# A change to a kernel

A Trainium2 kernel in raw Bass. Each change is traced through the code before it is run; then its result is given, and at the end why.

## The inputs

From the reference program:

~~~python
kernel_name = 'mk_adaln_ffn_d1_seqx_r4_dd4f9b'
_drawn_inputs = setup_inputs
def setup_inputs(seed: int=0):
    np.random.seed(seed)
    _w = jnp.asarray
    def _rec_inputs():
        import jax
        import jax.numpy as jnp
        _rk = jax.random.key(seed)
        x = -0.000125 + 0.9999 * jax.random.normal(jax.random.fold_in(_rk, 1), (8, 256, 1024), jnp.float32)
        _lenS = 256 - jax.random.randint(jax.random.fold_in(_rk, 7), (8,), 0, max(1, 256 // 4) + 1, jnp.int32)
        _lenS2 = 256 - jax.random.randint(jax.random.fold_in(_rk, 8), (8,), 0, max(1, 256 // 4) + 1, jnp.int32)
        itok_B_3_7 = jax.random.randint(jax.random.fold_in(_rk, 11), (8,), 3, 8, jnp.int32)
        return (x, itok_B_3_7)
    x, itok_B_3_7 = _rec_inputs()
    def _L0_cond_setup():
        import jax, jax.numpy as jnp
        import numpy as np
        MAX_LORAS, OUT, IN = (8, 1024, 1024)
        B, S = (4, 512)
        key = jax.random.key(seed)
        k1, k2, k3 = jax.random.split(key, 3)
        x = jax.random.normal(k1, (B, S, IN), dtype=jnp.float32)
        weight = jax.random.normal(k2, (MAX_LORAS, OUT, IN), dtype=jnp.float32) * 0.02
        adapter_ids = jax.random.randint(k3, (B,), 0, MAX_LORAS, dtype=jnp.int32)
        return {'x': x, 'weight': weight, 'adapter_ids': adapter_ids}
    _L0_cond_all = _L0_cond_setup()
    _L0_cond_in = {k: v for k, v in _L0_cond_all.items() if k in ('weight',)}
    del _L0_cond_all
    def _L0_ffn_setup():
        import jax, jax.numpy as jnp
        import numpy as np
        D_IN = 1024
        D_OUT = 1024
        RANK = 16
        NUM_EXPERTS = 8
        TOP_K = 2
        SCALING = 32.0 / RANK
        key = jax.random.key(seed)
        ks = jax.random.split(key, 6)
        x = jax.random.normal(ks[0], (4, 512, D_IN), dtype=jnp.float32)
        W_base = jax.random.normal(ks[1], (D_OUT, D_IN), dtype=jnp.float32) * (1.0 / np.sqrt(D_IN))
        b_base = jax.random.normal(ks[2], (D_OUT,), dtype=jnp.float32) * 0.01
        W_router = jax.random.normal(ks[3], (NUM_EXPERTS, D_IN), dtype=jnp.float32) * 0.01
        A_stack = jax.random.uniform(ks[4], (NUM_EXPERTS, RANK, D_IN), dtype=jnp.float32, minval=-1.0, maxval=1.0) * (1.0 / np.sqrt(D_IN))
        B_stack = jax.random.normal(ks[5], (NUM_EXPERTS, D_OUT, RANK), dtype=jnp.float32) * 0.02
        return {'x': x, 'W_base': W_base, 'b_base': b_base, 'W_router': W_router, 'A_stack': A_stack, 'B_stack': B_stack}
    _L0_ffn_all = _L0_ffn_setup()
    _L0_ffn_in = {k: v for k, v in _L0_ffn_all.items() if k in ('W_base', 'b_base', 'W_router', 'A_stack', 'B_stack')}
    del _L0_ffn_all
    return {'x': x, 'itok_B_3_7': itok_B_3_7, 'L0_cond_weight': _L0_cond_in['weight'], 'L0_ffn_W_base': _L0_ffn_in['W_base'], 'L0_ffn_b_base': _L0_ffn_in['b_base'], 'L0_ffn_W_router': _L0_ffn_in['W_router'], 'L0_ffn_A_stack': _L0_ffn_in['A_stack'], 'L0_ffn_B_stack': _L0_ffn_in['B_stack']}
def setup_inputs(seed=0):
    import zlib
    import numpy as np
    out = dict(_drawn_inputs(seed))
    spreads = {}
    factors = {'L0_ffn_b_base': 6.611}
    for name, (base, spread) in spreads.items():
        noise = np.random.default_rng([zlib.crc32(name.encode()), seed]).standard_normal(out[name].shape)
        drawn = base * np.exp(spread * noise) if base else spread * noise
        out[name] = jnp.asarray(drawn.astype(out[name].dtype))
    for name, factor in factors.items():
        out[name] = (out[name] * factor).astype(out[name].dtype)
    return out
~~~

## The kernel

This version passes the check below. Parts that the changes do not touch are left out, as marked.

~~~python
from contextlib import ExitStack
import concourse.bass as bass
import numpy as np
from concourse import mybir
from concourse.alu_op_type import AluOpType as ALU
F32 = mybir.dt.float32
F32R = mybir.dt.float32r
ACT = mybir.ActivationFunctionType
AX = mybir.AxisListType
P = 128
SEQS, TOK, D = 8, 256, 1024
KT = D // P
HT = KT // 2
EXPERTS, RANK = 8, 16
SCALING = 32.0 / RANK
PAIRS = SEQS // 2
PTOK = 2 * TOK
NQ = PTOK // P
GROUPS = 2
GSEQS = SEQS // GROUPS
SLOT = D
RAW = 6
WSLOTS = 4
OUTS = 12
HI, LO = 0, 1
CG = 4
NR = P // CG
C_ALL = EXPERTS * EXPERTS
P1, P2, P5, P6, P7, P4, P3 = range(7)
PRODUCTS = 7
R0, R1, R2 = 0, 2, 4
S_FROM = {P1: R0, P2: R1, P5: R1, P6: R1, P7: R0, P4: R2, P3: R1}
QUARTERS = [("A11", R0, (0, 0)), ("A12", R1, (0, 1)), ("A21", R2, (1, 0)), ("A22", R1, (1, 1)),
            ("A22b", R2, (1, 1)), ("A12b", R0, (0, 1))]
STARTS = 4
START = [("x", 0, 0), ("x", 0, 1), ("w", 0, 0), ("w", 0, 1), ("w", 0, 2), ("w", 0, 3)]
X0, X1, W0, W1 = range(STARTS)
ACT_MOVES = [(X0, 0, 4), (X1, 0, 4)]
SP_MOVES = [(W0, 0, 4), (W0, 4, 8), (W1, 0, 4), (W1, 4, 8)]
HI_PIECES = [(X0, 0, 2), (X0, 2, 4), (X1, 0, 2), (X1, 2, 4), (W0, 0, 2), (W0, 2, 4), (W0, 4, 8), (W1, 0, 4),
             (W1, 4, 8)]
LO_PIECES = [(X0, 0, 2), (X0, 2, 4), (X1, 0, 2), (X1, 2, 4), (W0, 0, 4), (W0, 4, 8), (W1, 0, 4), (W1, 4, 8)]
START_STEPS = [(0, 0, 8), (1, 0, 4), (1, 4, 8)]
WARM, WARM_N = 26, 2 * P
INNER = [(P1, "t1"), ("Y", "Y"), (P6, "t2"), (P5, "C22"), (P7, "t3"), (P3, "C12"), (P4, "C21")]
INNER_TILES = [(j, m) for j, _ in INNER for m in range(HT if j == "Y" else HT // 2)]
INNER_W = {P1: (0, 0), P2: (0, 1), P4: (1, 1)}
INNER_X = {P1: (0, 0), P2: (1, 0), P3: (1, 1)}
U_SUMS, V_SUMS = (P5, P6, P7, P3), (P5, P6, P7, P4)
U_PLACE = (P1, P2, P6, P5, P7, P3, P4)
def inner(g, j, m):
    return g * len(INNER_TILES) + INNER_TILES.index((j, m)) + 1
RESIDENT = {(0, 5): [("a", 0, 0)], (2, 5): [("b", 0, 0)]}
def step_ring(s, t):
    last = s % GSEQS == GSEQS - 1
# ... lines 56 to 76 left out
def slot_of(s, t):
    return (t + 2 * (s // GSEQS)) % WSLOTS
def pair_of(g, j):
    return (2 * j + 2 * g) % WSLOTS
def base_splits(g):
    def s(j):
        return [("S", g, (j, 0)), ("S", g, (j, 1))]
    def t(j):
        return [("T", g, (j, 0)), ("T", g, (j, 1))]
    n = GSEQS * (g + 1)
    last = g == GROUPS - 1
    return {"window": s(P2) + t(P2), P1: t(P5), P2: s(P5) + t(P6), P5: s(P6) + t(P7), P6: s(P7) + t(P4),
            P7: s(P4),
            P4: [("U", g, P1), ("U", g, P2)] + ([] if last else [("x", n, 0), ("x", n, 1)]) +
                [("V", g, P6), ("U", g, P6), ("V", g, P5), ("U", g, P5), ("V", g, P7)],
            P3: [("U", g, P7), ("U", g, P3), ("U", g, P4), ("V", g, P4)] +
                ([] if last else [("w", n, 0), ("w", n, 1), ("w", n, 2), ("w", n, 3)])}
def split_order():
    order = START[STARTS:]
    for g in range(GROUPS):
        for s in range(GSEQS * g, GSEQS * (g + 1)):
            for t in range(KT):
                order += step_splits(s, t)
        stages = base_splits(g)
        for stage in ("window", P1, P2, P5, P6, P7, P4, P3):
            order += stages[stage]
    return order
SPLIT = {key: n + 1 for n, key in enumerate(split_order())}
def sum_order():
    order = [("bd", 0, 0)]
    for g in range(GROUPS):
        for kind, j in (("T", P5), ("S", P5), ("T", P6), ("S", P6), ("T", P7), ("S", P7), ("T", P4), ("S", P3)):
            order += [(kind, g, (j, 0)), (kind, g, (j, 1))]
        order += [("V", g, P5), ("V", g, P6), ("U", g, P5), ("U", g, P6), ("V", g, P7), ("V", g, P4), ("U", g, P7),
                  ("U", g, P3)]
    return order
SUM = {key: n + 1 for n, key in enumerate(sum_order())}
def load_order():
# ... lines 115 to 124 left out
        for key in ring:
# ... lines 126 to 129 left out
LOADS = load_order()
LANDED = {}
for _n, (_key, _slot) in enumerate(LOADS):
    LANDED[_key] = (_slot, 16 * sum(q == _slot for _, q in LOADS[:_n + 1]))
def piece_count(pieces, i, k):
    return next(n + 1 for n, (j, a, b) in enumerate(pieces) if j == i and a <= k < b)
def tile_steps(i):
    return KT if START[i][0] == "w" else HT
FIRSTS = [(c, m) for c in ("t1", "t2", "t3", "C21") for m in range(HT)]
PASSES = [(c, m) for c in ("C11", "C22") for m in range(HT)]
def firsted(g, c, m):
    return g * len(FIRSTS) + FIRSTS.index((c, m)) + 1
def passed(g, c, m):
    return g * len(PASSES) + PASSES.index((c, m)) + 1
def with_residual(g, c, m):
    return 16 * (2 * g + (2 if c == "C21" else 1) if OUT_SLOT[c] + m < HT else g + 1)
def made(g, j, m):
    return g * (PRODUCTS - 1) * HT + j * HT + m + 1
OUT_SLOT = {"t1": 0, "C11": 0, "t2": 4, "C12": 4, "t3": 8, "C22": 8, "C21": 0}
OUT_HALF = {"t1": (0, 0), "C11": (0, 0), "t2": (0, 1), "C12": (0, 1), "t3": (1, 1), "C22": (1, 1), "C21": (1, 0)}
def build(nc, x, ids, w_cond, w_base, w_router, lora_a, lora_b, bias, consts, out):
    with ExitStack() as ctx:
        def sb(name, shape, dt=F32):
            return ctx.enter_context(nc.sbuf_tensor(name, shape, dt))
        def psum(name):
            return ctx.enter_context(nc.psum_tensor(name, [P, 512], F32))
        def sem(name):
            return ctx.enter_context(nc.semaphore(name))
        raw = sb("raw", [P, RAW, SLOT])
        x_hl = sb("x_hl", [P, 2, KT, 2, TOK], F32R)
        wc_hl = sb("wc_hl", [P, WSLOTS, 2, KT, P], F32R)
        xp = sb("xp", [P, 2, KT, PTOK])
        xc_hl = sb("xc_hl", [P, KT, 2, PTOK], F32R)
        a_hl = sb("a_hl", [P, 2, KT, P], F32R)
        b_hl = sb("b_hl", [P, 2, KT + HT, P], F32R)
        out_sb = sb("out_sb", [P, OUTS, PTOK])
# ... lines 166 to 185 left out
        before = const_sb[:].rearrange("p (e j) -> p e j", e=EXPERTS)
        bank_x = [psum(f"bank_x{m}") for m in range(HT)]
        bank_y = [psum(f"bank_y{m}") for m in range(HT)]
# ... lines 189 to 193 left out
        raw_in = [sem(f"raw_in{i}") for i in range(RAW)]
# ... lines 195 to 199 left out
        lo_done = sem("lo_done")
        summed = sem("summed")
# ... lines 202 to 216 left out
        product_done = sem("product_done")
        first_done = sem("first_done")
        pass_done = sem("pass_done")
        res_in = [sem(f"res_in{i}") for i in range(OUTS)]
        stored = [sem(f"stored{i}") for i in range(OUTS)]
        inner_done = sem("inner_done")
        inner_pass = sem("inner_pass")
        end_stored = [sem(f"end_stored{n}") for n in range(6)]
        block = ctx.enter_context(nc.Block())
        GATE_STEPS = 14
# ... lines 227 to 233 left out
        def t_plain(j):
            if j == P2:
                return xp[:, 0, HT:KT]
            return xp[:, 1, 0:HT] if j == P7 else xp[:, 0, 0:HT]
        def half(v, h):
            n = v.shape[1] // 2
            return v[:, h * n:(h + 1) * n]
        def w_quarter(r, c):
            return raw[:, R1 + r].rearrange("p (m k n) -> p m k n", m=2, k=HT)[:, :, 2 * c:2 * c + 2]
        def x_quarter(r, c):
            return xp[:, 1, HT + 2 * r:HT + 2 * r + 2, c * TOK:(c + 1) * TOK]
        def u_plain(j):
            if j in INNER_W:
                return w_quarter(*INNER_W[j])
            return xp[:, 0, HT:KT].rearrange("p k n -> p (k n)") \
                .rearrange("p (q m k n) -> p q m k n", q=4, m=2, k=2)[:, U_SUMS.index(j)]
        def v_plain(j):
            return xp[:, 1, 0:HT].rearrange("p k n -> p (k n)") \
                .rearrange("p (q k n) -> p q k n", q=4, k=2)[:, V_SUMS.index(j)]
        def u_split(g, j, hl):
            q = U_PLACE.index(j)
            if q < 4:
                v = wc_hl[:, pair_of(g, P3) + q // 2, hl, q % 2 * HT:(q % 2 + 1) * HT]
            else:
                v = xc_hl[:, 0:HT].rearrange("p k h n -> p (k h n)") \
                    .rearrange("p (q h i n) -> p q h i n", q=4, h=2, i=HT)[:, q - 4, hl]
            return v.rearrange("p (m k) n -> p m k n", m=2)
        def v_split(j, hl):
            if j in INNER_X:
                r, c = INNER_X[j]
                return xc_hl[:, HT + 2 * r:HT + 2 * r + 2, hl, c * TOK:(c + 1) * TOK]
            return x_hl[:, 1].rearrange("p k h n -> p (k h n)") \
                .rearrange("p (q h k n) -> p q h k n", q=4, h=2, k=2)[:, V_SUMS.index(j), hl]
        def split_dst(key, hl):
            kind, i, j = key
            if kind in ("U", "V"):
                return u_split(i, j, hl) if kind == "U" else v_split(j, hl)
            if kind == "w":
                return wc_hl[:, slot_of(i, j), hl]
            if kind == "x":
                return x_hl[:, i % 2, HT * j:HT * (j + 1), hl, :]
            if kind == "S":
                return wc_hl[:, pair_of(i, j[0]) + j[1], hl]
            if kind == "T":
                return half(t_buffer(j[0]), j[1])[:, :, hl]
            if kind == "a":
                return a_hl[:, hl]
            return b_hl[:, hl, 0:KT] if kind == "b" else b_hl[:, hl, KT:]
        def split_src(key):
            kind, i, j = key
            if kind in ("U", "V"):
                return u_plain(j) if kind == "U" else v_plain(j)
            if kind == "T":
                return half(t_plain(j[0]), j[1])
            if kind == "S":
                slot = S_FROM[j[0]] + j[1]
            else:
                slot = LANDED[("b", 0, 0) if kind == "bd" else key][0]
            v = raw[:, slot].rearrange("p (k n) -> p k n", n=TOK if kind == "x" else P)
            return v[:, 0:HT] if kind == "bd" else v
# ... lines 294 to 303 left out
        def _(sp):
# ... lines 305 to 346 left out
            for n, (j, i, m, a, b) in enumerate(ends):
                sp.wait_ge(inner_pass, inner(g, j, i))
                nc.sync.dma_start(out[2 * g + 1, m, :, a:b], out_sb[:, o + m, a:b]).then_inc(end_stored[n], 16)
            for o in range(OUTS):
                in_c12 = OUT_SLOT["C12"] <= o < OUT_SLOT["C12"] + HT
                sp.wait_ge(stored[o], 16 * (2 * GROUPS if o < HT else GROUPS - 1 if in_c12 else GROUPS))
            for s in end_stored:
                sp.wait_ge(s, 16)
        @block.gpsimd
        def _(pool):
            nc.gpsimd.memset(gate_pad[:], 0.0).then_inc(gate_clear, 1)
            pool.wait_ge(cond_done, 3)
            nc.gpsimd.dma_start(wr_sb[:], w_router).then_inc(wr_in, 16)
            nc.gpsimd.dma_start(const_sb[:], consts).then_inc(consts_in, 16)
            nc.gpsimd.dma_start(bias_sb[:], bias).then_inc(bias_in, 16)
            def residual(g, c, m):
                pool.wait_ge(first_done, firsted(g, c, m))
                oh, n = OUT_HALF[c]
                p = 2 * g + n
                src = x[2 * p:2 * p + 2, oh, :, m * TOK:(m + 1) * TOK].rearrange("b p n -> p b n")
                o = OUT_SLOT[c] + m
                nc.gpsimd.dma_start(out_sb[:, o].rearrange("p (b n) -> p b n", b=2), src, accum_op=ALU.add) \
                    .then_inc(res_in[o], 16)
            def store(g, c, m):
                oh, n = OUT_HALF[c]
                o = OUT_SLOT[c] + m
                if c == "C12":
                    pool.wait_ge(inner_pass, inner(g, P3, m) if m < 2 else inner(g, P4, m - 2))
                elif c == "C21":
                    pool.wait_ge(res_in[o], with_residual(g, c, m))
                else:
                    pool.wait_ge(pass_done, passed(g, c, m))
# ... lines 379 to 408 left out
        def _(act):
            def hi(key):
                kind, i, j = key
                if key in SUM:
                    act.wait_ge(summed, SUM[key])
                elif kind == "S":
                    name = {P1: "A11", P2: "A12", P4: "A22b"}[j[0]]
                    slot, landed = LANDED[name, i, j[1]]
                    act.wait_ge(raw_in[slot], landed)
                elif kind == "U":
                    act.wait_ge(summed, SUM["S", i, (P3, 1)])
                elif kind != "T":
                    slot, landed = LANDED[key]
                    act.wait_ge(raw_in[slot], landed)
                if kind == "S" and j[0] >= P5:
                    act.wait_ge(product_done, made(i, j[0] - 2, 2 * j[1] + 1))
                if kind == "T" and j[0] in (P6, P7, P4):
                    act.wait_ge(product_done, made(i, {P6: P1, P7: P2, P4: P5}[j[0]], HT - 1))
                if kind == "U":
                    q = U_PLACE.index(j)
                    act.wait_ge(product_done, made(i, P7, q // 2 * 2 + 1) if q < 4 else made(i, P4, HT - 1))
                if kind == "V":
                    act.wait_ge(product_done, made(i, P7, HT - 1))
                if kind == "x" and i and i % GSEQS == 0:
                    act.wait_ge(product_done, made(i // GSEQS - 1, P6, HT - 1))
                if kind == "x" and i > GSEQS and i % GSEQS == 1:
                    act.wait_ge(product_done, made(i // GSEQS - 1, P7, HT - 1))
                if kind == "w" and i and i % GSEQS == 0 and j < 4:
                    before = i // GSEQS - 1
                    if j < 2:
                        act.wait_ge(product_done, made(before, P4, 2 * j + 1))
                    else:
                        act.wait_ge(inner_done, inner(before, "Y", 1) if j == 2 else inner(before, P5, 1))
                nc.scalar.copy(split_dst(key, HI), split_src(key)).then_inc(hi_done, 1)
            def first_pass(g, c, m):
                o = OUT_SLOT[c] + m
                j = {"t1": P1, "t2": P6, "t3": P7, "C21": P4}[c]
                i = HT * OUT_HALF[c][0] + m
                if c == "C21":
                    act.wait_ge(stored[o], 16 * (2 * g + 1))
                elif g:
                    act.wait_ge(stored[o], 16 * g * (2 if o < HT else 1))
                act.wait_ge(product_done, made(g, j, m))
                nc.scalar.activation(out_sb[:, o], bank_x[m][:], ACT.Identity, bias=bias_sb[:, i:i + 1]) \
                    .then_inc(first_done, 1)
# ... lines 454 to 471 left out
            for g in range(GROUPS):
# ... lines 473 to 495 left out
                def his(keys):
                    for key in keys:
                        hi(key)
                his(stages[P1])
                if g == 0:
                    act.wait_ge(bias_in, 16)
                first_pass(g, "t1", 0)
                first_pass(g, "t1", 1)
# ... lines 504 to 508 left out
                his(stages[P5])
                his(stages[P6][:2])
                first_pass(g, "t2", 0)
                his(stages[P6][2:])
                for m in range(1, HT):
                    first_pass(g, "t2", m)
                his(stages[P7])
                for m in range(HT - 1):
                    first_pass(g, "t3", m)
                his(stages[P4][:1])
                first_pass(g, "t3", HT - 1)
                n = len(stages[P4]) - 5
                his(stages[P4][1:n])
                first_pass(g, "C21", 0)
                his(stages[P4][n:n + 2])
                first_pass(g, "C21", 1)
                his(stages[P4][n + 2:n + 4])
                first_pass(g, "C21", 2)
                his(stages[P4][n + 4:])
                first_pass(g, "C21", 3)
                his(stages[P3])
        @block.vector
        def _(dve):
            nc.vector.memset(h_hl[:, HI, 0, 0:WARM_N].bitcast(F32), 0.0).then_inc(warm_clear, 1)
            def lo(key):
                dve.wait_ge(hi_done, SPLIT[key])
                nc.vector.tensor_tensor(split_dst(key, LO), split_src(key), split_dst(key, HI).bitcast(F32),
                                        ALU.subtract).then_inc(lo_done, 1)
            def total(dst, a, b, op):
                nc.vector.tensor_tensor(dst, a, b, op).then_inc(summed, 1)
            def t_sum(j):
                for h in range(2):
                    x11, x21 = half(xp[:, 0, 0:HT], h), half(xp[:, 0, HT:KT], h)
                    x12, x22 = half(xp[:, 1, 0:HT], h), half(xp[:, 1, HT:KT], h)
                    if j == P5:
                        total(x11, x12, x11, ALU.subtract)
                    elif j == P6:
                        total(x11, x22, x11, ALU.subtract)
                    elif j == P7:
                        total(x12, x22, x12, ALU.subtract)
                    else:
                        total(x11, x21, x11, ALU.subtract)
            def s_sum(g, j):
                for h in range(2):
                    r0, r1, r2 = raw[:, R0 + h], raw[:, R1 + h], raw[:, R2 + h]
                    if j == P5:
                        for name in ("A21", "A22"):
                            slot, landed = LANDED[name, g, h]
                            dve.wait_ge(raw_in[slot], landed)
                        total(r1, r2, r1, ALU.add)
                    elif j == P6:
                        total(r1, r1, r0, ALU.subtract)
                    elif j == P7:
                        total(r0, r0, r2, ALU.subtract)
                    else:
                        slot, landed = LANDED["A12b", g, h]
                        dve.wait_ge(raw_in[slot], landed)
                        total(r1, r0, r1, ALU.subtract)
            def last_pass(g, c, m):
                o = OUT_SLOT[c] + m
                dve.wait_ge(product_done, made(g, {"C11": P2, "C22": P7}[c], m))
                dve.wait_ge(res_in[o], with_residual(g, {"C11": "t1", "C22": "t3"}[c], m))
                nc.vector.tensor_tensor(out_sb[:, o], bank_y[m][:], out_sb[:, o], ALU.add).then_inc(pass_done, 1)
            def u_sum(g, j):
                dve.wait_ge(summed, SUM["U", g, {P6: P5, P3: P6}[j]] if j in (P6, P3) else SUM["S", g, (P3, 1)])
                a, b, op = {P5: (w_quarter(1, 0), w_quarter(1, 1), ALU.add),
                            P6: (u_plain(P5), w_quarter(0, 0), ALU.subtract),
                            P7: (w_quarter(0, 0), w_quarter(1, 0), ALU.subtract),
                            P3: (w_quarter(0, 1), u_plain(P6), ALU.subtract)}[j]
                total(u_plain(j), a, b, op)
            def v_sum(g, j):
                if j in (P6, P4):
                    dve.wait_ge(summed, SUM["V", g, {P6: P5, P4: P6}[j]])
                a, b = {P5: (x_quarter(0, 1), x_quarter(0, 0)), P6: (x_quarter(1, 1), v_plain(P5)),
                        P7: (x_quarter(1, 1), x_quarter(0, 1)), P4: (x_quarter(1, 0), v_plain(P6))}[j]
                total(v_plain(j), a, b, ALU.subtract)
            def inner_passed(g, j, m):
                o = OUT_SLOT["C12"]
                if (j, m) in ((P1, 0), (P1, 1), ("Y", 2), ("Y", 3)):
                    dve.wait_ge(res_in[o + m], with_residual(g, "t2", m))
                else:
                    dve.wait_ge(inner_pass, {"Y": inner(g, P1, m % 2), P6: inner(g, "Y", m % 2),
                                             P5: inner(g, "Y", 2 + m % 2), P7: inner(g, P5, m % 2),
                                             P3: inner(g, P6, m % 2), P4: inner(g, "Y", 2 + m % 2)}[j])
                dve.wait_ge(inner_done, inner(g, j, m))
                if j == "Y":
                    dst, ps = out_sb[:, o + m], bank_y[m][:]
                else:
                    c = 0 if j in (P1, P4) else TOK
                    dst = out_sb[:, o + m + (0 if j in (P1, P6, P3) else 2), c:c + TOK]
                    ps = bank_x[m + (2 if j in (P5, P3) else 0)][:, 0:TOK]
                nc.vector.tensor_tensor(dst, ps, dst, ALU.add).then_inc(inner_pass, 1)
            def last_stages(g):
                def los(*keys):
                    for key in keys:
                        lo(key)
                n = GSEQS * (g + 1)
                last = g == GROUPS - 1
                los(("U", g, P1))
# ... lines 608 to 717 left out
            for g in range(GROUPS):
# ... lines 719 to 766 left out
                t_sum(P4)
                for key in stages[P6][2:]:
                    lo(key)
                for key in stages[P7]:
                    lo(key)
                s_sum(g, P3)
                last_stages(g)
        @block.tensor
        def _(pe):
            def product(ps, w_hi, w_lo, v_hi, v_lo, start, stop, resumed=False):
                nc.tensor.matmul(ps, w_hi, v_hi, start=start, stop=False, skip_group_check=resumed)
                nc.tensor.matmul(ps, w_hi, v_lo, start=False, stop=False, skip_group_check=resumed)
                return nc.tensor.matmul(ps, w_lo, v_hi, start=False, stop=stop, skip_group_check=resumed)
            def cond_bank(s, t):
                c = s * KT + t
                if s % GSEQS == 0 and t < HT:
                    if s:
                        pe.wait_ge(inner_pass, inner(s // GSEQS - 1, P4 if t < 2 else P3, t % 2))
                else:
                    pe.wait_ge(xc_summed, c - HT + 1)
# ... lines 787 to 840 left out
            def lora_down(p):
                if p == 0:
                    pe.wait_ge(lo_done, SPLIT["a", 0, 0])
                for k in range(KT):
                    if k == 0 or k >= KT - 2:
                        pe.wait_ge(xc_lo, p * (2 * KT) + KT + (KT - 2 if k == 0 else k + 1))
                    mm = product(ps_h[:], a_hl[:, HI, k], a_hl[:, LO, k], xc_hl[:, k, HI], xc_hl[:, k, LO],
                                 k == 0, k == KT - 1)
                mm.then_inc(h_done, 1)
            def lora_up(ps, i, n):
                return product(ps, b_hl[:, HI, i], b_hl[:, LO, i], h_hl[:, n, HI], h_hl[:, n, LO], False, True,
                               resumed=True)
            def wait_bank(g, j, m):
# ... lines 854 to 857 left out
                elif j in (P5, P6, P7, P4):
                    if j == P5:
                        pe.wait_ge(pass_done, passed(g, "C11", m))
                    else:
                        pe.wait_ge(first_done, firsted(g, {P6: "t1", P7: "t2", P4: "t3"}[j], m))
            def inner_tile(g, j, m, ps, resumed):
                pe.wait_ge(lo_done, SPLIT["U", g, j])
                if j not in INNER_X:
                    pe.wait_ge(lo_done, SPLIT["V", g, j])
                for k in range(2):
                    mm = product(ps, u_split(g, j, HI)[:, m, k], u_split(g, j, LO)[:, m, k], v_split(j, HI)[:, k],
                                 v_split(j, LO)[:, k], not resumed and k == 0, k == 1, resumed=resumed)
                return mm
            def third(g):
                for j, m in INNER_TILES:
                    if j == "Y":
                        pe.wait_ge(pass_done, passed(g, "C22", m))
                        if m < 2:
                            inner_tile(g, P2, m, bank_y[m][:, 0:TOK], True)
                        mm = lora_up(bank_y[m][:], KT + m, 1)
                    else:
                        b = m + (2 if j in (P5, P3) else 0)
                        if j in (P1, P5):
                            pe.wait_ge(first_done, firsted(g, "C21", b))
                        else:
                            pe.wait_ge(inner_pass, inner(g, {P6: P1, P7: P6, P4: P7, P3: P5}[j], m))
                        mm = inner_tile(g, j, m, bank_x[b][:, 0:TOK], j not in (P1, P5))
                    mm.then_inc(inner_done, 1)
            def second(g, j):
                ps = bank_x if j in (P1, P6, P7, P4) else bank_y
                first = j in (P1, P2, P5)
                v = t_buffer(j)
                for m in range(HT):
                    if m % 2 == 0:
                        pe.wait_ge(lo_done, SPLIT["S", g, (j, m // 2)])
                    wait_bank(g, j, m)
                    for k in range(HT):
                        if m == 0 and k % 2 == 0:
                            pe.wait_ge(lo_done, SPLIT["T", g, (j, k // 2)])
                        w = pair_of(g, j) + m // 2
                        i = m % 2 * HT + k
                        mm = product(ps[m][:], wc_hl[:, w, HI, i], wc_hl[:, w, LO, i], v[:, k, HI], v[:, k, LO],
                                     first and k == 0, k == HT - 1, resumed=not first)
                    if j == P2:
                        if m == 0:
                            pe.wait_ge(lo_done, SPLIT["bd", 0, 0])
                        mm = lora_up(bank_y[m][:], m, 0)
                    if j == P7:
                        if m == 0:
                            pe.wait_ge(h_split, 2 * g + 2)
                        mm = lora_up(bank_y[m][:], HT + m, 1)
                    if j == P4:
                        mm = lora_up(bank_x[m][:], HT + m, 0)
                    mm.then_inc(product_done, 1)
# ... lines 912 to 914 left out
            for g in range(GROUPS):
# ... lines 916 to 921 left out
                    if s % 2:
                        router(s // 2)
                        lora_down(s // 2)
                for j in (P1, P2, P5, P6, P7, P4):
                    second(g, j)
                third(g)
def kernel(x, itok_B_3_7, L0_cond_weight, L0_ffn_W_base, L0_ffn_b_base, L0_ffn_W_router, L0_ffn_A_stack,
           L0_ffn_B_stack):
    import concourse.bacc as bacc
# ... lines 931 to 957 left out
    args = [nc.dram_tensor(n, a.shape, mybir.dt.from_np(a.dtype), kind="ExternalInput").ap()
            for n, a in arrays.items()]
    out = nc.dram_tensor("out", (PAIRS, KT, P, PTOK), F32, kind="ExternalOutput").ap()
# ... lines 961 to 964 left out
~~~

## The check

Each version is built for the chip and then run in the instruction-level simulator with its race detector on. The run must end, and the outputs must be finite and agree with the reference within bounds. A version can fail by a data race, a semaphore race, a deadlock, NaN or inf, wrong values, a read of memory that it has not written, or a refusal by the build. The simulator fills memory that was never written with NaN and refuses most reads of bytes that still belong to an earlier tile. The race detector takes semaphore waits and drains, with what follows from them, as order. Queue order serves between TensorE's matmuls and transposes, except in the row-tile case below; on another engine it does not order a compute instruction's write after an earlier compute instruction's read, whatever the distance. It also counts as data races, when nothing orders them, two engines on one PSUM bank and 32-partition quadrant, reads included; two matmuls from different row tiles of one tiling mode into one bank and quadrant; and two Pool instructions in which different Q7 cores both read or both write the same 16 partitions, the cores being counted from each operand's start partition. A wait on an engine's compute instruction covers its earlier compute instructions. Most reads of SBUF or PSUM bytes last written under another tensor's name are refused, padding included.

## Change 1, to the kernel above

~~~diff
--- before.py
+++ after.py
@@ -47,7 +47,10 @@
 INNER_W = {P1: (0, 0), P2: (0, 1), P4: (1, 1)}
 INNER_X = {P1: (0, 0), P2: (1, 0), P3: (1, 1)}
 U_SUMS, V_SUMS = (P5, P6, P7, P3), (P5, P6, P7, P4)
+FOUR_TILES = [(j, m) for j in (P1, P2, P6, P5, P7, P3, P4) for m in range(HT // 2)]
 U_PLACE = (P1, P2, P6, P5, P7, P3, P4)
+def four(j, m):
+    return FOUR_TILES.index((j, m)) + 1
 def inner(g, j, m):
     return g * len(INNER_TILES) + INNER_TILES.index((j, m)) + 1
 RESIDENT = {(0, 5): [("a", 0, 0)], (2, 5): [("b", 0, 0)]}
@@ -85,12 +88,20 @@
         return [("T", g, (j, 0)), ("T", g, (j, 1))]
     n = GSEQS * (g + 1)
     last = g == GROUPS - 1
-    return {"window": s(P2) + t(P2), P1: t(P5), P2: s(P5) + t(P6), P5: s(P6) + t(P7), P6: s(P7) + t(P4),
-            P7: s(P4),
-            P4: [("U", g, P1), ("U", g, P2)] + ([] if last else [("x", n, 0), ("x", n, 1)]) +
-                [("V", g, P6), ("U", g, P6), ("V", g, P5), ("U", g, P5), ("V", g, P7)],
-            P3: [("U", g, P7), ("U", g, P3), ("U", g, P4), ("V", g, P4)] +
-                ([] if last else [("w", n, 0), ("w", n, 1), ("w", n, 2), ("w", n, 3)])}
+    out = {"window": s(P2) + t(P2), P1: t(P5), P2: s(P5) + t(P6), P5: s(P6) + t(P7)}
+    if last:
+        out[P6] = s(P7)
+        out[P7] = [("v", g, j) for j in (P1, P2, P6, P5)] + [("u", g, j) for j in (P1, P2, P6, P5)] + \
+            [("v", g, j) for j in (P7, P3, P4)] + [("u", g, P7), ("U", g, P1), ("U", g, P2)]
+        out[P4] = [("u", g, P3), ("u", g, P4), ("V", g, P6), ("U", g, P6), ("V", g, P5), ("U", g, P5)]
+        out[P3] = [("V", g, P7), ("U", g, P7), ("U", g, P3), ("U", g, P4), ("V", g, P4)]
+    else:
+        out[P6] = s(P7) + t(P4)
+        out[P7] = s(P4)
+        out[P4] = [("U", g, P1), ("U", g, P2), ("x", n, 0), ("x", n, 1), ("V", g, P6), ("U", g, P6), ("V", g, P5),
+                   ("U", g, P5), ("V", g, P7)]
+        out[P3] = [("U", g, P7), ("U", g, P3), ("U", g, P4), ("V", g, P4)] + [("w", n, t) for t in range(4)]
+    return out
 def split_order():
     order = START[STARTS:]
     for g in range(GROUPS):
@@ -105,10 +116,16 @@
 def sum_order():
     order = [("bd", 0, 0)]
     for g in range(GROUPS):
-        for kind, j in (("T", P5), ("S", P5), ("T", P6), ("S", P6), ("T", P7), ("S", P7), ("T", P4), ("S", P3)):
+        for kind, j in (("T", P5), ("S", P5), ("T", P6), ("S", P6), ("T", P7), ("S", P7), ("T", P4)):
             order += [(kind, g, (j, 0)), (kind, g, (j, 1))]
-        order += [("V", g, P5), ("V", g, P6), ("U", g, P5), ("U", g, P6), ("V", g, P7), ("V", g, P4), ("U", g, P7),
-                  ("U", g, P3)]
+        if g == GROUPS - 1:
+            order += [("V", g, j) for j in V_SUMS] + [("v", g, j) for j in V_SUMS]
+        order += [("S", g, (P3, 0)), ("S", g, (P3, 1))]
+        if g == GROUPS - 1:
+            order += [("u", g, j) for j in U_SUMS] + [("U", g, j) for j in U_SUMS]
+        else:
+            order += [("V", g, P5), ("V", g, P6), ("U", g, P5), ("U", g, P6), ("V", g, P7), ("V", g, P4), ("U", g, P7),
+                      ("U", g, P3)]
     return order
 SUM = {key: n + 1 for n, key in enumerate(sum_order())}
 def load_order():
@@ -219,6 +236,8 @@
         pass_done = sem("pass_done")
         res_in = [sem(f"res_in{i}") for i in range(OUTS)]
         stored = [sem(f"stored{i}") for i in range(OUTS)]
+        four_done = sem("four_done")
+        four_pass = sem("four_pass")
         inner_done = sem("inner_done")
         inner_pass = sem("inner_pass")
         end_stored = [sem(f"end_stored{n}") for n in range(6)]
@@ -238,36 +257,60 @@
         def half(v, h):
             n = v.shape[1] // 2
             return v[:, h * n:(h + 1) * n]
-        def w_quarter(r, c):
-            return raw[:, R1 + r].rearrange("p (m k n) -> p m k n", m=2, k=HT)[:, :, 2 * c:2 * c + 2]
-        def x_quarter(r, c):
-            return xp[:, 1, HT + 2 * r:HT + 2 * r + 2, c * TOK:(c + 1) * TOK]
-        def u_plain(j):
+        def w_quarter(first, r, c):
+            return raw[:, first + r].rearrange("p (m k n) -> p m k n", m=2, k=HT)[:, :, 2 * c:2 * c + 2]
+        def x_quarter(i, k0, r, c):
+            return xp[:, i, k0 + 2 * r:k0 + 2 * r + 2, c * TOK:(c + 1) * TOK]
+        def w_sum(v, q):
+            return v.rearrange("p (q m k n) -> p q m k n", q=4, m=2, k=2)[:, q]
+        def x_sum(v, q):
+            return v.rearrange("p (q k n) -> p q k n", q=4, k=2)[:, q]
+        def plain_buffer(i, k0):
+            return xp[:, i, k0:k0 + HT].rearrange("p k n -> p (k n)")
+        def split_quarter(v, q, hl):
+            return v.rearrange("p k h n -> p (k h n)").rearrange("p (q h n) -> p q h n", q=4, h=2)[:, q, hl]
+        def u_plain(g, kind, j):
             if j in INNER_W:
-                return w_quarter(*INNER_W[j])
-            return xp[:, 0, HT:KT].rearrange("p k n -> p (k n)") \
-                .rearrange("p (q m k n) -> p q m k n", q=4, m=2, k=2)[:, U_SUMS.index(j)]
-        def v_plain(j):
-            return xp[:, 1, 0:HT].rearrange("p k n -> p (k n)") \
-                .rearrange("p (q k n) -> p q k n", q=4, k=2)[:, V_SUMS.index(j)]
-        def u_split(g, j, hl):
+                return w_quarter(R1 if kind == "U" else R2, *INNER_W[j])
+            q = U_SUMS.index(j)
+            if kind == "u":
+                return w_sum(raw[:, R0:R0 + 2].rearrange("p s n -> p (s n)"), q)
+            return w_sum(plain_buffer(0, 0 if g == GROUPS - 1 else HT), q)
+        def v_plain(kind, j):
+            if kind == "v" and j in INNER_X:
+                return x_quarter(0, 0, *INNER_X[j])
+            q = V_SUMS.index(j)
+            return x_sum(plain_buffer(0, HT) if kind == "v" else plain_buffer(1, 0), q)
+        def u_split(g, kind, j, hl):
             q = U_PLACE.index(j)
             if q < 4:
-                v = wc_hl[:, pair_of(g, P3) + q // 2, hl, q % 2 * HT:(q % 2 + 1) * HT]
+                v = wc_hl[:, pair_of(g, P3 if kind == "U" else P4) + q // 2, hl, q % 2 * HT:(q % 2 + 1) * HT]
+                return v.rearrange("p (m k) n -> p m k n", m=2)
+            if kind == "U":
+                v = split_quarter(xc_hl[:, 0:HT], q - 4, hl)
             else:
-                v = xc_hl[:, 0:HT].rearrange("p k h n -> p (k h n)") \
-                    .rearrange("p (q h i n) -> p q h i n", q=4, h=2, i=HT)[:, q - 4, hl]
-            return v.rearrange("p (m k) n -> p m k n", m=2)
-        def v_split(j, hl):
-            if j in INNER_X:
+                v = split_quarter(x_hl[:, 0], 3, hl) if j == P7 else split_quarter(x_hl[:, 1], 0 if j == P3 else 1, hl)
+            return v.rearrange("p (m k n) -> p m k n", m=2, k=2)
+        def v_split(g, kind, j, hl):
+            if kind == "V" and j in INNER_X:
                 r, c = INNER_X[j]
                 return xc_hl[:, HT + 2 * r:HT + 2 * r + 2, hl, c * TOK:(c + 1) * TOK]
-            return x_hl[:, 1].rearrange("p k h n -> p (k h n)") \
-                .rearrange("p (q h k n) -> p q h k n", q=4, h=2, k=2)[:, V_SUMS.index(j), hl]
+            if kind == "v":
+                first = (P1, P2, P6, P5)
+                v = split_quarter(xc_hl[:, 0:HT], first.index(j), hl) if j in first else \
+                    split_quarter(x_hl[:, 0], (P7, P3, P4).index(j), hl)
+            elif g < GROUPS - 1:
+                v = split_quarter(x_hl[:, 1], V_SUMS.index(j), hl)
+            else:
+                v = {P6: split_quarter(x_hl[:, 1], 2, hl), P5: split_quarter(x_hl[:, 1], 3, hl),
+                     P7: split_quarter(xc_hl[:, 0:HT], 3, hl), P4: split_quarter(x_hl[:, 0], 0, hl)}[j]
+            return v.rearrange("p (k n) -> p k n", k=2)
         def split_dst(key, hl):
             kind, i, j = key
-            if kind in ("U", "V"):
-                return u_split(i, j, hl) if kind == "U" else v_split(j, hl)
+            if kind in ("U", "u"):
+                return u_split(i, kind, j, hl)
+            if kind in ("V", "v"):
+                return v_split(i, kind, j, hl)
             if kind == "w":
                 return wc_hl[:, slot_of(i, j), hl]
             if kind == "x":
@@ -281,8 +324,10 @@
             return b_hl[:, hl, 0:KT] if kind == "b" else b_hl[:, hl, KT:]
         def split_src(key):
             kind, i, j = key
-            if kind in ("U", "V"):
-                return u_plain(j) if kind == "U" else v_plain(j)
+            if kind in ("U", "u"):
+                return u_plain(i, kind, j)
+            if kind in ("V", "v"):
+                return v_plain(kind, j)
             if kind == "T":
                 return half(t_plain(j[0]), j[1])
             if kind == "S":
@@ -360,7 +405,10 @@
             nc.gpsimd.dma_start(const_sb[:], consts).then_inc(consts_in, 16)
             nc.gpsimd.dma_start(bias_sb[:], bias).then_inc(bias_in, 16)
             def residual(g, c, m):
-                pool.wait_ge(first_done, firsted(g, c, m))
+                if c == "C21" and g == GROUPS - 1:
+                    pool.wait_ge(four_pass, four(P3, m) if m < 2 else four(P4, m - 2))
+                else:
+                    pool.wait_ge(first_done, firsted(g, c, m))
                 oh, n = OUT_HALF[c]
                 p = 2 * g + n
                 src = x[2 * p:2 * p + 2, oh, :, m * TOK:(m + 1) * TOK].rearrange("b p n -> p b n")
@@ -415,6 +463,11 @@
                     name = {P1: "A11", P2: "A12", P4: "A22b"}[j[0]]
                     slot, landed = LANDED[name, i, j[1]]
                     act.wait_ge(raw_in[slot], landed)
+                elif kind == "u":
+                    slot, landed = LANDED["A22b", i, INNER_W[j][0]]
+                    act.wait_ge(raw_in[slot], landed)
+                elif kind == "v":
+                    act.wait_ge(summed, SUM["T", i, (P4, 1)])
                 elif kind == "U":
                     act.wait_ge(summed, SUM["S", i, (P3, 1)])
                 elif kind != "T":
@@ -424,11 +477,23 @@
                     act.wait_ge(product_done, made(i, j[0] - 2, 2 * j[1] + 1))
                 if kind == "T" and j[0] in (P6, P7, P4):
                     act.wait_ge(product_done, made(i, {P6: P1, P7: P2, P4: P5}[j[0]], HT - 1))
-                if kind == "U":
+                if kind in ("U", "u"):
                     q = U_PLACE.index(j)
-                    act.wait_ge(product_done, made(i, P7, q // 2 * 2 + 1) if q < 4 else made(i, P4, HT - 1))
+                    if q < 4:
+                        act.wait_ge(product_done, made(i, P7 if kind == "U" else P6, q // 2 * 2 + 1))
+                    elif kind == "u":
+                        act.wait_ge(product_done, made(i, P6 if j == P7 else P7, HT - 1))
+                    elif i < GROUPS - 1:
+                        act.wait_ge(product_done, made(i, P4, HT - 1))
+                    else:
+                        act.wait_ge(four_done, four(P5, 1))
+                if kind == "v":
+                    act.wait_ge(product_done, made(i, P6 if j in (P7, P3, P4) else P5, HT - 1))
                 if kind == "V":
-                    act.wait_ge(product_done, made(i, P7, HT - 1))
+                    if i == GROUPS - 1 and j in (P7, P4):
+                        act.wait_ge(four_done, four(P5 if j == P7 else P7, 1))
+                    else:
+                        act.wait_ge(product_done, made(i, P7, HT - 1))
                 if kind == "x" and i and i % GSEQS == 0:
                     act.wait_ge(product_done, made(i // GSEQS - 1, P6, HT - 1))
                 if kind == "x" and i > GSEQS and i % GSEQS == 1:
@@ -509,6 +574,25 @@
                 his(stages[P5])
                 his(stages[P6][:2])
                 first_pass(g, "t2", 0)
+                if g == GROUPS - 1:
+                    his(stages[P7][:2])
+                    first_pass(g, "t2", 1)
+                    his(stages[P7][2:4])
+                    first_pass(g, "t2", 2)
+                    his(stages[P7][4:6])
+                    first_pass(g, "t2", 3)
+                    his(stages[P7][6:10])
+                    first_pass(g, "t3", 0)
+                    his(stages[P7][10:12])
+                    first_pass(g, "t3", 1)
+                    first_pass(g, "t3", 2)
+                    his(stages[P7][12:])
+                    first_pass(g, "t3", 3)
+                    for m in range(HT):
+                        first_pass(g, "C21", m)
+                    his(stages[P4])
+                    his(stages[P3])
+                    continue
                 his(stages[P6][2:])
                 for m in range(1, HT):
                     first_pass(g, "t2", m)
@@ -517,14 +601,13 @@
                     first_pass(g, "t3", m)
                 his(stages[P4][:1])
                 first_pass(g, "t3", HT - 1)
-                n = len(stages[P4]) - 5
-                his(stages[P4][1:n])
+                his(stages[P4][1:4])
                 first_pass(g, "C21", 0)
-                his(stages[P4][n:n + 2])
+                his(stages[P4][4:6])
                 first_pass(g, "C21", 1)
-                his(stages[P4][n + 2:n + 4])
+                his(stages[P4][6:8])
                 first_pass(g, "C21", 2)
-                his(stages[P4][n + 4:])
+                his(stages[P4][8:])
                 first_pass(g, "C21", 3)
                 his(stages[P3])
         @block.vector
@@ -569,19 +652,39 @@
                 dve.wait_ge(product_done, made(g, {"C11": P2, "C22": P7}[c], m))
                 dve.wait_ge(res_in[o], with_residual(g, {"C11": "t1", "C22": "t3"}[c], m))
                 nc.vector.tensor_tensor(out_sb[:, o], bank_y[m][:], out_sb[:, o], ALU.add).then_inc(pass_done, 1)
-            def u_sum(g, j):
-                dve.wait_ge(summed, SUM["U", g, {P6: P5, P3: P6}[j]] if j in (P6, P3) else SUM["S", g, (P3, 1)])
-                a, b, op = {P5: (w_quarter(1, 0), w_quarter(1, 1), ALU.add),
-                            P6: (u_plain(P5), w_quarter(0, 0), ALU.subtract),
-                            P7: (w_quarter(0, 0), w_quarter(1, 0), ALU.subtract),
-                            P3: (w_quarter(0, 1), u_plain(P6), ALU.subtract)}[j]
-                total(u_plain(j), a, b, op)
-            def v_sum(g, j):
+            def u_sum(g, j, kind="U"):
+                r = R1 if kind == "U" else R2
+                if kind == "u":
+                    for h in range(2):
+                        slot, landed = LANDED["A22b", g, h]
+                        dve.wait_ge(raw_in[slot], landed)
+                dve.wait_ge(summed, SUM[kind, g, {P6: P5, P3: P6}[j]] if j in (P6, P3) else SUM["S", g, (P3, 1)])
+                a, b, op = {P5: (w_quarter(r, 1, 0), w_quarter(r, 1, 1), ALU.add),
+                            P6: (u_plain(g, kind, P5), w_quarter(r, 0, 0), ALU.subtract),
+                            P7: (w_quarter(r, 0, 0), w_quarter(r, 1, 0), ALU.subtract),
+                            P3: (w_quarter(r, 0, 1), u_plain(g, kind, P6), ALU.subtract)}[j]
+                total(u_plain(g, kind, j), a, b, op)
+            def v_sum(g, j, kind="V"):
+                i, k0 = (1, HT) if kind == "V" else (0, 0)
                 if j in (P6, P4):
-                    dve.wait_ge(summed, SUM["V", g, {P6: P5, P4: P6}[j]])
-                a, b = {P5: (x_quarter(0, 1), x_quarter(0, 0)), P6: (x_quarter(1, 1), v_plain(P5)),
-                        P7: (x_quarter(1, 1), x_quarter(0, 1)), P4: (x_quarter(1, 0), v_plain(P6))}[j]
-                total(v_plain(j), a, b, ALU.subtract)
+                    dve.wait_ge(summed, SUM[kind, g, {P6: P5, P4: P6}[j]])
+                elif kind == "v":
+                    dve.wait_ge(summed, SUM["T", g, (P4, 1)])
+                x11, x12, x21, x22 = (x_quarter(i, k0, r, c) for r in range(2) for c in range(2))
+                a, b = {P5: (x12, x11), P6: (x22, v_plain(kind, P5)), P7: (x22, x12), P4: (x21, v_plain(kind, P6))}[j]
+                total(v_plain(kind, j), a, b, ALU.subtract)
+            def four_passed(g, j, m):
+                o = OUT_SLOT["C21"]
+                t = m + (2 if j in (P5, P7, P4) else 0)
+                if j in (P1, P6, P5, P4):
+                    dve.wait_ge(first_done, firsted(g, "C21", t))
+                else:
+                    dve.wait_ge(four_pass, four({P2: P1, P7: P5, P3: P6}[j], m))
+                dve.wait_ge(four_done, four(j, m))
+                c = 0 if j in (P1, P2, P4) else TOK
+                dst = out_sb[:, o + t, c:c + TOK]
+                ps = bank_x[m + 2][:, 0:TOK] if j in (P5, P3) else bank_x[m][:, TOK:] if j == P2 else bank_x[m][:, 0:TOK]
+                nc.vector.tensor_tensor(dst, ps, dst, ALU.add).then_inc(four_pass, 1)
             def inner_passed(g, j, m):
                 o = OUT_SLOT["C12"]
                 if (j, m) in ((P1, 0), (P1, 1), ("Y", 2), ("Y", 3)):
@@ -598,10 +701,54 @@
                     dst = out_sb[:, o + m + (0 if j in (P1, P6, P3) else 2), c:c + TOK]
                     ps = bank_x[m + (2 if j in (P5, P3) else 0)][:, 0:TOK]
                 nc.vector.tensor_tensor(dst, ps, dst, ALU.add).then_inc(inner_pass, 1)
+            def los(*keys):
+                for key in keys:
+                    lo(key)
+            def fours(g, *js):
+                for j in js:
+                    for m in range(2):
+                        four_passed(g, j, m)
+            def inners(g, *js):
+                for j in js:
+                    for m in range(HT if j == "Y" else 2):
+                        inner_passed(g, j, m)
+            def last_stages_four(g):
+                for j in V_SUMS:
+                    v_sum(g, j)
+                for j in V_SUMS:
+                    v_sum(g, j, "v")
+                los(*stages[P7][:4])
+                s_sum(g, P3)
+                for j in U_SUMS:
+                    u_sum(g, j, "u")
+                los(*stages[P7][4:12])
+                for j in U_SUMS:
+                    u_sum(g, j)
+                last_pass(g, "C22", 0)
+                los(*stages[P7][12:])
+                last_pass(g, "C22", 1)
+                los(*stages[P4][:2])
+                fours(g, P1, P2)
+                last_pass(g, "C22", 2)
+                fours(g, P6)
+                los(*stages[P4][2:4])
+                fours(g, P5)
+                last_pass(g, "C22", 3)
+                fours(g, P7)
+                los(*stages[P4][4:5])
+                fours(g, P3)
+                los(*stages[P4][5:])
+                fours(g, P4)
+                los(*stages[P3][:1])
+                inners(g, P1)
+                los(*stages[P3][1:2])
+                inner_passed(g, "Y", 0)
+                los(*stages[P3][2:4])
+                for m in range(1, HT):
+                    inner_passed(g, "Y", m)
+                los(*stages[P3][4:])
+                inners(g, P6, P5, P7, P3, P4)
             def last_stages(g):
-                def los(*keys):
-                    for key in keys:
-                        lo(key)
                 n = GSEQS * (g + 1)
                 last = g == GROUPS - 1
                 los(("U", g, P1))
@@ -767,6 +914,9 @@
                 t_sum(P4)
                 for key in stages[P6][2:]:
                     lo(key)
+                if g == GROUPS - 1:
+                    last_stages_four(g)
+                    continue
                 for key in stages[P7]:
                     lo(key)
                 s_sum(g, P3)
@@ -860,28 +1010,45 @@
                         pe.wait_ge(pass_done, passed(g, "C11", m))
                     else:
                         pe.wait_ge(first_done, firsted(g, {P6: "t1", P7: "t2", P4: "t3"}[j], m))
-            def inner_tile(g, j, m, ps, resumed):
-                pe.wait_ge(lo_done, SPLIT["U", g, j])
-                if j not in INNER_X:
-                    pe.wait_ge(lo_done, SPLIT["V", g, j])
+            def inner_tile(g, kind, j, m, ps, resumed):
+                pe.wait_ge(lo_done, SPLIT[kind, g, j])
+                tok = "V" if kind == "U" else "v"
+                if (tok, g, j) in SPLIT:
+                    pe.wait_ge(lo_done, SPLIT[tok, g, j])
+                w_hi, w_lo = u_split(g, kind, j, HI), u_split(g, kind, j, LO)
+                v_hi, v_lo = v_split(g, tok, j, HI), v_split(g, tok, j, LO)
                 for k in range(2):
-                    mm = product(ps, u_split(g, j, HI)[:, m, k], u_split(g, j, LO)[:, m, k], v_split(j, HI)[:, k],
-                                 v_split(j, LO)[:, k], not resumed and k == 0, k == 1, resumed=resumed)
+                    mm = product(ps, w_hi[:, m, k], w_lo[:, m, k], v_hi[:, k], v_lo[:, k], not resumed and k == 0,
+                                 k == 1, resumed=resumed)
                 return mm
+            def fourth(g):
+                for m in range(HT):
+                    pe.wait_ge(first_done, firsted(g, "t3", m))
+                    lora_up(bank_x[m][:], HT + m, 0).then_inc(product_done, 1)
+                for j, m in FOUR_TILES:
+                    b = m + (2 if j in (P5, P3) else 0)
+                    if j in (P1, P2, P5):
+                        pe.wait_ge(first_done, firsted(g, "C21", b))
+                    else:
+                        pe.wait_ge(four_pass, four({P6: P1, P7: P6, P4: P7, P3: P5}[j], m))
+                    ps = bank_x[b][:, TOK:] if j == P2 else bank_x[b][:, 0:TOK]
+                    inner_tile(g, "u", j, m, ps, j not in (P1, P5)).then_inc(four_done, 1)
             def third(g):
                 for j, m in INNER_TILES:
                     if j == "Y":
                         pe.wait_ge(pass_done, passed(g, "C22", m))
                         if m < 2:
-                            inner_tile(g, P2, m, bank_y[m][:, 0:TOK], True)
+                            inner_tile(g, "U", P2, m, bank_y[m][:, 0:TOK], True)
                         mm = lora_up(bank_y[m][:], KT + m, 1)
                     else:
                         b = m + (2 if j in (P5, P3) else 0)
-                        if j in (P1, P5):
+                        if j in (P1, P5) and g == GROUPS - 1:
+                            pe.wait_ge(four_pass, four(P4 if j == P1 else P3, m))
+                        elif j in (P1, P5):
                             pe.wait_ge(first_done, firsted(g, "C21", b))
                         else:
                             pe.wait_ge(inner_pass, inner(g, {P6: P1, P7: P6, P4: P7, P3: P5}[j], m))
-                        mm = inner_tile(g, j, m, bank_x[b][:, 0:TOK], j not in (P1, P5))
+                        mm = inner_tile(g, "U", j, m, bank_x[b][:, 0:TOK], j not in (P1, P5))
                     mm.then_inc(inner_done, 1)
             def second(g, j):
                 ps = bank_x if j in (P1, P6, P7, P4) else bank_y
@@ -922,8 +1089,12 @@
                     if s % 2:
                         router(s // 2)
                         lora_down(s // 2)
-                for j in (P1, P2, P5, P6, P7, P4):
+                for j in (P1, P2, P5, P6, P7):
                     second(g, j)
+                if g == GROUPS - 1:
+                    fourth(g)
+                else:
+                    second(g, P4)
                 third(g)
 def kernel(x, itok_B_3_7, L0_cond_weight, L0_ffn_W_base, L0_ffn_b_base, L0_ffn_W_router, L0_ffn_A_stack,
            L0_ffn_B_stack):
~~~

### Trace

1. Hunks in order.
- `FOUR_TILES` and `four`: indices for 14 tiles, P1 to P4 with m 0..1.
- `base_splits`: for the last group, `S`/`T` of P4 are replaced by `u`/`v` keys.
- `sum_order`: four `v` and four `u` sums are added in the last group, and the `V`/`U` order changes.
- Semaphores `four_done` and `four_pass` are added.
- Views: `w_quarter`, `x_quarter`, `u_plain`, `v_plain`, `u_split`, `v_split`, over raw R0..R2, xp, wc_hl, xc_hl and x_hl.
- Pool `residual`: C21 in the last group waits on `four_pass`.
- ACT: waits in `hi` and the last-group sequence.
- DVE: `u_sum`, `v_sum`, `four_passed`, `last_stages_four`.
- PE: `inner_tile`, `fourth` and `third` on bank_x and bank_y; `second(g, P4)` is skipped for g = 1.

2. Counts. The order gives P1=0, P2=1, P5=2, P6=3, P7=4, P4=5, P3=6. `four` gives P1: 1,2; P2: 3,4; P6: 5,6; P5: 7,8; P7: 9,10; P3: 11,12; P4: 13,14. PE emits that order. DVE calls `fours(g, P1, P2)`, `fours(g, P6)`, `fours(g, P5)`, P7, P3, P4, which is the same. `fourth` adds four `product_done` increments through `lora_up(...)`, so `made(1, P4, m)` = 24+20+m+1 = 45..48 still matches. The counts hold.

3. Split count. Stage P7 holds 14 keys: v P1,P2,P6,P5; u P1,P2,P6,P5; v P7,P3,P4; u P7; U P1,P2. ACT slices [:2], [2:4], [4:6], [6:10], [10:12], [12:] cover all 14. DVE slices [:4], [4:12], [12:] cover them too. Stage P4 has 6 keys, and DVE takes [:2], [2:4], [4:5], [5:]. Stage P3 has 5, and DVE takes [:1], [1:2], [2:4], [4:]. No key is missed.

4. Sum count. DVE runs V P5,P6,P7,P4, then v of the same four, then `s_sum(g, P3)`, then the `u` sums, then the `U` sums. `sum_order` lists exactly that, with `V_SUMS` = (P5,P6,P7,P4) and `U_SUMS` = (P5,P6,P7,P3). This agrees.

5. Could the split targets be overwritten early? `u` with q<4 goes to `pair_of(1, P4)` = (10+2)%4 = 0, the pair used by P6: (6+2)%4 = 0. The hi waits `made(i, P6, q // 2 * 2 + 1)`, which covers tiles 0..1 for q 0..1 and tiles 2..3 for q 2..3. `U` goes to slot (12+2)%4 = 2, P7's pair (8+2)%4 = 2, with a wait on `made(i, P7, ...)`. Both close.

6. Could the new waits form a cycle? `fourth` needs `first_done` of t3, and ACT gives t3 tiles 0..3 after `hi` keys that need at most P7 tile 1 and the `S` P3 sum. `first_pass(g, "C21", m)` then needs only the lora tile. V P7 hi waits `four(P5, 1)` = 8. PE reaches tile 8 from `u`/`v` P5, C21 firsts and `four_pass` >= 2. DVE issues `fours(g, P1, P2)` before any stage P3 key. V P4 waits `four(P7, 1)` = 10, and DVE asks for it only after `fours(..., P7)`. No cycle shows in the printed lines. The load ring, `store`, `t_buffer` and `wait_bank` are partly left out.

7. Operands. `four_passed` is a DVE `tensor_tensor` with one PSUM input (`ps`) and one SBUF input and output, which is legal fp32. The other new sums are SBUF only.

8. Does P2 keep its values at columns 256..511 of bank_x[m]? P1 starts with `not resumed and k == 0` on columns 0..255. By the Trainium skill's PSUM page, a first matmul clears the written bits of the whole 2 KiB bank in the written quadrants. P2's `start=False` write therefore overwrites first and then adds. The output halves also match: P1+P2 go to tile m columns 0, P1+P6 and P5+P3 to tile m columns TOK, P5 and P1+P6+P7 to tile m+2 columns TOK, and P4's total to tile m+2 columns 0. The arithmetic closes.

9. Does that placement leave bank_x[m] shared by two engines? DVE for (P1, 0) waits `four_done` >= 1 and reads `bank_x[0][:, 0:TOK]`. PE for (P2, 0) waits in `fourth`:
`if j in (P1, P2, P5): pe.wait_ge(first_done, firsted(g, "C21", b))`.
It then writes `bank_x[0][:, TOK:]`. That `first_done` value was already needed by (P1, 0) and says nothing about DVE's read. The other waits are in `inner_tile`: `lo_done` for u P2 and v P2. DVE issues both in `los(*stages[P7][:4])` and `los(*stages[P7][4:12])`, before `fours(g, P1, P2)`. They are earlier than the read and cannot order it.
In the other direction, DVE's (P1, 0) waits only for tile 1, while P2's tile 0 is tile 3. Neither side is ordered.

10. Does a later DVE wait cover it? `last_pass(g, "C22", 0)` and `(..., 1)` wait for P7's products and residuals. Those are before `fourth`. The stage P4 keys [:2] are u P3 and u P4, whose hi waits `made(i, P7, HT - 1)`. ACT's earlier C21 passes wait for the lora tiles `made(1, P4, m)`, also before P1. Nothing printed implies that P2's matmuls finished before DVE's read of P1.

11. The next pair, m = 0. PE (P6, 0) waits `four_pass` >= `four(P1, 0)` = 1 and then writes `bank_x[0][:, 0:TOK]`. DVE's next accesses are (P1, 1) on bank_x[1] and then (P2, 0) on `bank_x[0][:, TOK:]`. The latter read produces `four_pass` = 3, which PE never waited for. After `four_pass` = 1, PE may write the bank that DVE still has to read, and m = 1 repeats this with `four_pass` 2 against 4. If DVE is late enough that P2's matmuls ended by luck, this second pair opens at the moment DVE passes P1, so the accesses lie close in time.

12. Do disjoint columns excuse it? One [P, 512] fp32 tensor fills 2048 bytes, a whole bank, and both sides cover all 128 partitions. The Trainium skill's PSUM page says that TensorE writing and VectorE reading one bank and quadrant collide even at disjoint columns. The check counts the same. This is an unordered pair on every schedule.

13. The remaining tiles: P5 starts bank_x[2], bank_x[3] after the C21 firsts. P7 waits `four(P6, m)`, which covers P1 and P2 reads. P3 waits P5, P4 waits P7. In `third`, P1 waits `four(P4, m)` and P5 waits `four(P3, m)`. These close. A further question is V P5 writing `xp[:, 1, 0:HT]` with no wait of its own after DVE's lo of T P7 read it. Lines between them are left out, so it stays open and would be the same class of fault.

14. Weighing: counts, sums, placements and arithmetic agree, and no printed deadlock appears. The certain fault is P2 sharing P1's bank while the waits protect only columns. PE (P2, m) against DVE's read for P1, and PE (P6, m) against DVE's read for P2, are unordered. The forecast is a data race through a PSUM bank conflict.

Verdict before the run: it fails with a data race (chance of passing: 4 in 100).

### Result

The version failed with a data race.

~~~text
PsumBankConflict: PSUM bank conflict (core 0): DVE READ(bank_x0) and the earlier PE WRITE(bank_x0) both use PSUM bank 0, partitions 0-31, and nothing orders them: the earlier instruction is PE instruction #1988 and engine DVE is only synchronized with PE instructions through #1976.
Prior Instruction I-4991 :  PE Matmult out=[dt.float32@bank_x0_set+256:[[512, 128], [1, 256]]] in=[dt.float32r@xc_hl_set+1280:[[8192, 128], [1, 256]], dt.float32r@wc_hl_set+1664:[[8192, 128], [1, 128]]] start_tensor_calc=False stop_tensor_calc=True tile_size=(128, 128) tile_position=(0, 0)  update:S[four_done]++1
Current Instruction I-2485 : DVE TensorTensor wait:S[four_done]>=1 out=[dt.float32@out_sb_set:[[6144, 128], [1, 256]]] in=[dt.float32@bank_x0_set:[[512, 128], [1, 256]], dt.float32@out_sb_set:[[6144, 128], [1, 256]]] op=AluOpType.add  update:S[four_pass]++1
~~~

## Trying a fix

Step 9 found this: DVE's read of `bank_x0` for (P1, 0), with `four_done` >= 1, meets PE #1988, which writes columns from 256 for (P2, 0), while DVE is synchronized only through #1976. P2 has to wait for P1's `four_pass`, and P6 for P2's. Step 13's open reuse is likely uncovered too and gets a `lo_done` wait.

~~~diff
--- before.py
+++ after.py
@@ -714,4 +714,5 @@
                         inner_passed(g, j, m)
             def last_stages_four(g):
+                dve.wait_ge(lo_done, SPLIT["T", g, (P7, 1)])
                 for j in V_SUMS:
                     v_sum(g, j)
@@ -1028,8 +1029,8 @@
                 for j, m in FOUR_TILES:
                     b = m + (2 if j in (P5, P3) else 0)
-                    if j in (P1, P2, P5):
+                    if j in (P1, P5):
                         pe.wait_ge(first_done, firsted(g, "C21", b))
                     else:
-                        pe.wait_ge(four_pass, four({P6: P1, P7: P6, P4: P7, P3: P5}[j], m))
+                        pe.wait_ge(four_pass, four({P2: P1, P6: P2, P7: P6, P4: P7, P3: P5}[j], m))
                     ps = bank_x[b][:, TOK:] if j == P2 else bank_x[b][:, 0:TOK]
                     inner_tile(g, "u", j, m, ps, j not in (P1, P5)).then_inc(four_done, 1)
~~~

PE now writes P2 only after `four_pass` 1 or 2, and P6 only after 3 or 4, so each bank passes between PE and DVE in turn. DVE reaches the P1 passes without needing P2, and the `lo_done` count comes from splits issued earlier, so no cycle appears. No count changes. What remains is a second fault behind the first, most likely in Pool's left-out order or in buffer reuse. Chance of passing: 80 in 100.

The patched version passed the check.

The run bears out the cure for the two PSUM pairs; the patched version was not run on a chip. The two map entries give up the overlap of P2 with DVE's P1 read on one bank, and of P6 with the P2 read. The `lo_done` wait rests on a guess about left-out lines. No run tested it alone, and neither message nor result shows that it was needed, so it may be more order than the fault required.

## Why change 1 failed

The rule is in the check and on the Trainium skill's PSUM page: two engines may not be on one bank and quadrant at once, even at disjoint columns. Before the change, `second(g, P4)` finished each C21 tile over the full width of one `bank_x` bank, which ACT read after `product_done`. In `third`, P2 went to `bank_y[m]` after `pass_done`, and on each `bank_x` bank every tile after the first waited for the `inner_pass` of that bank's last read.

A chip would be harmed if the accesses overlap. The page measures `PSUM_COLLISION` with status 1004, and colliding readers mostly get wrong data.

The trace in hindsight. The forecast was right. Steps 9 and 12 decided it, and both hold. Step 6 is false in two details that do not change its conclusion. The `hi` keys before the t3 tiles include u P6, u P5 and u P7, which wait for their own `u` sums, later in `SUM` than the `S` P3 sum. `first_pass(g, "C21", m)` also waits on `stored[o]`, not only on the lora tile.

Step 11's second pair, PE (P6, m) against DVE's P2 read, is real by the code but is not named by the message. The patched version closes it with the entry `P6: P2`.

Step 13's question: the patched version adds a `lo_done` wait there together with the bank waits, so its pass alone does not tell whether the left-out lines already gave that order. Step 6 rested partly on left-out lines as well. The patched version ran to its end, so it shows no deadlock in the simulator.

To carry over. When a change puts a second product in the free columns of a PSUM bank that another engine also reads, check that its matmuls and that read are ordered one way or the other wherever they share a quadrant. Check the same for the read of the second product and the bank's next writer.
